# Flamingo-style block: selective scan, expert MLP and two attention stages

A Trainium2 kernel in raw Bass, and a series of changes to it. Each change is traced through the code, then its result is given.

The kernel runs a normalised selective-scan (Mamba) stage, a gated mixture-of-experts stage and two attention stages, each added into `x` by `residual` or `finish2`. Every engine has its own program, and semaphores such as `xdbl`, `w_ready` and `o_norm1` order all traffic between them; `link` makes an engine wait for its own last result. One SBUF tensor, `area`, is laid out anew for the scan, the expert stage and attention by resetting `used[0]`, so loads for one stage land on buffers of the stage before. The scan makes 2·16 trips in which the tensor engine spreads rows into PSUM, the scalar engine makes `dA`, gpsimd makes `dBu`, and the vector engine scans and multiplies. The eight PSUM banks and `xn` are reused in the same way throughout.

## The inputs

The reference program's inputs, by name, type and shape:

~~~text
x: float32 [4, 256, 256]
ctx_1024: float32 [4, 256, 128]
fside_BxSx2_0: float32 [4, 256, 2]
g_xattn: float32 [2]
g_ffn: float32 [2]
L0_xattn_in_proj_w: float32 [256, 128]
L0_xattn_conv_w: float32 [256, 1, 4]
L0_xattn_conv_b: float32 [256]
L0_xattn_x_proj_w: float32 [40, 256]
L0_xattn_dt_proj_w: float32 [256, 8]
L0_xattn_dt_proj_b: float32 [256]
L0_xattn_A_log: float32 [256, 16]
L0_xattn_D: float32 [256]
L0_ffn_gate_w: float32 [8, 256]
L0_ffn_gate_proj: float32 [8, 176, 256]
L0_ffn_up_proj: float32 [8, 176, 256]
L0_ffn_down_proj: float32 [8, 256, 176]
L1_xattn_Wq: float32 [256, 256]
L1_xattn_Wkv: float32 [128, 512]
L1_xattn_Wout: float32 [256, 256]
L1_xattn_bout: float32 [256]
L1_ffn_W_gate: float32 [16, 256]
L1_ffn_W_qkv: float32 [768, 256]
~~~

## The kernel

This version passes the check below. Parts that the changes do not touch are left out, as marked.

~~~python
from contextlib import ExitStack
import concourse.bass as bass
from concourse import mybir
F32 = mybir.dt.float32
BF16 = mybir.dt.bfloat16
I32 = mybir.dt.int32
ALU = mybir.AluOpType
ACT = mybir.ActivationFunctionType
AX = mybir.AxisListType
P = 128
B, L, C = 4, 256, 256
T = B * L // P
NT = B * L
CTX = 128
NS, RANK, KCONV = 16, 8, 4
E, FD = 8, 176
NF = E * FD // P
H1, D1 = 32, 8
H2, D2 = 16, 16
EPS = 1e-5
SMALL = 0.05
TWO_PI_HI = 6.28125
TWO_PI_LO = 2.0 * 3.141592653589793 - 6.28125
ROUND = 12582912.0
PI_IN = 3.1415925
def flamingo_program(nc, d, out):
    ctx = ExitStack()
    with ctx:
        def sb(name, shape, dt=F32):
            return ctx.enter_context(nc.sbuf_tensor(name, shape, dt))
        sems = {}
        def S(name):
            if name not in sems:
                sems[name] = ctx.enter_context(nc.semaphore(name))
            return sems[name]
        x = sb("x", [P, T, C])
        xn = sb("xn", [P, T, C])
        xnT = sb("xnT", [P, 2, NT])
        stats = sb("stats", [P, T, 6])
        mv = sb("mv", [P, T, 2])
# ... lines 41 to 62 left out
        ex8 = sb("ex8", [E, NF, P])
        k1T = sb("k1T", [P, 2, NT])
        k2T = sb("k2T", [P, 2, NT])
        vaug = sb("vaug", [P, T, H1, 32])
        cosT = sb("cosT", [P, NT])
        sinT = sb("sinT", [P, NT])
        area = sb("area", [P, 22000])
        used = [0]
        def part(shape, dt=F32, rows=P):
            n = 1
            for s in shape:
                n *= s
            w = n if dt != BF16 else n // 2
            a = area[0:rows, used[0]:used[0] + w]
            used[0] += w
            if dt != F32:
                a = a.bitcast(dt)
            if len(shape) == 2:
                a = a.rearrange("p (a b) -> p a b", a=shape[0])
# ... lines 82 to 84 left out
        wk1 = part([C]); wk2 = part([C]); wv = part([C]); win = part([C])
        ctxT = part([NT])
        xproj = part([2, 104]); dtw = part([C]); convw = part([2, KCONV]); convb = part([2])
        dtb = part([2]); negA = part([2, NS]); Dp = part([2])
        pos = part([T, 2]); ang = part([T, 8]); rnd = part([T, 8]); trig = part([T, 8])
        ecs = part([2, P], rows=8); csT = part([NT], rows=8)
        sel = part([2 * NS, P], BF16, rows=96)
        dsplit = part([NT], BF16, rows=96)
        zg = part([2, NT]); u = part([2, NT]); dt = part([2, NT]); w = part([2, NT])
        scan0 = used[0]
        xin = part([2, B * (L + 3)]); mid3 = part([NT], rows=P); conv = part([2, NT])
        midb = part([NT], BF16, rows=96); lob = part([NT], BF16, rows=96); hib = part([NT], BF16, rows=96)
        end0 = used[0]
        xp = xin.rearrange("p a (b l) -> p a b l", b=B)
        absx = xin[:, :, 0:NT]
        expx = conv
        used[0] = scan0
        dA = [part([NT]) for _ in range(2)]
        end0 = max(end0, used[0])
        used[0] = scan0
        dA = [part([NT]) for _ in range(2)]
        Bsb = [area[:, 0:NT], area[:, NT:2 * NT]]
        dBu = part([2, NT]); hst = part([2, NT])
        prod = xn[:, :, :].rearrange("p (a t) c -> p a (t c)", a=2)
        assert max(end0, used[0]) <= 22000, (end0, used[0])
        yT = xnT
        used[0] = 0
        gateT = part([2, E * FD]); upT = part([2, E * FD]); downT = part([NF, C])
        hid = part([NF, 512])
        sg = part([2, 512]); h1 = part([2, 512])
        rl = part([T, E]); i1 = part([T, E]); i2 = part([T, E]); tmp8 = part([T, E]); tw = part([T, E])
        m1 = part([T]); m2 = part([T]); mi = part([T]); w1 = part([T]); w2 = part([T]); twT = part([NT], rows=8)
        assert used[0] <= 22000, used[0]
        used[0] = 0
        qm = part([2, 4, NT])
        Pb = [part([4 * 256]) for _ in range(4)]
        osb = part([8, 256]); qr = part([2, NT]); attn = part([T, C])
        mx = part([T, 64]); mTb = part([NT], BF16, rows=64); rec = part([T, H1]); mlow = part([NT], rows=64)
        assert used[0] <= 22000, used[0]
        qm2 = qm[:, :, 0:2, :]
        ksT = k1T[:, 0, :]
        krep = attn[:, :, 0:P]
        kv = k2T[:, 0, 0:256]
        gl = rec
# ... lines 129 to 132 left out
        psum = ctx.enter_context(nc.psum_tensor("psum", [P, 8, 512], F32))
        def bank(i, n=1):
            return psum[:, i:i + n, :].rearrange("p a b -> p (a b)")
# ... lines 136 to 140 left out
        def _(sp):
            def load(dst, name, s):
                sp.dma_start(dst, d[name]).then_inc(S(s), 16)
            load(ctxT, "ctxT", "ld_in")
            load(win, "win", "ld_in")
            sp.dma_start(x[:, :, :], xt).then_inc(S("ld_x"), 16)
            load(pos, "pos", "ld_pos")
            for dst, name in ((convw, "convw"), (convb, "convb"), (xproj, "xproj"), (dtb, "dtb"),
                              (negA, "alog"), (Dp, "dp"), (gates[:, :], "gates"), (ident[:, :], "ident"), (ecs, "ecs"),
                              (sel, "sel"), (hm1[:, :], "hm1"), (hm2[:, :], "hm2"), (consts[:, :], "consts")):
                load(dst, name, "ld_small")
            sp.dma_start(dtw[96:104, :], d["dtw"]).then_inc(S("ld_small"), 16)
            for dst, name in ((wv, "wv"), (wk1, "wk1"), (wk2, "wk2")):
                load(dst, name, "ld_kv")
            for dst, name in ((identb[:, :], "identb"), (negsel[:, :, :], "negsel"), (maskA[:, :, :], "maskA"),
                              (maskB[:, :, :], "maskB"), (rank8[:, :], "rank8"), (rank16[:, :], "rank16"),
                              (wq1[:, :, :], "wq1"), (wq2[:, :, :], "wq2"), (wout[:, :, :], "wout"),
                              (bout[:, :], "bout"), (wqkv[:, :, :], "wqkv"), (wg16[:, :, :], "wg16"),
                              (wg8[:, :, :], "wg8"), (ex8[:, :, :], "ex8"), (onesr[:, :], "onesr")):
                load(dst, name, "ld_late")
            sp.wait_ge(S("mamba_done"), 1)
            for dst, name in ((gateT, "gateT"), (upT, "upT")):
                load(dst, name, "ld_moe")
            load(downT, "downT", "ld_down")
            for t in range(T // 2):
                sp.wait_ge(S("fin_ready"), t + 1)
                sp.dma_start(ot[:, 2 * t:2 * t + 2, :], x[:, 2 * t:2 * t + 2, :]).then_inc(S("stored"), 16)
            sp.wait_ge(S("stored"), 16 * (T // 2))
        @block.tensor
        def _(pe):
            def turn_tiles(src_of, at, ready, done):
                for t in range(T):
                    pe.wait_ge(S(ready), t + 1)
                    for k in range(2):
                        m = pe.transpose(psum[:, at + 2 * k + t // 4, P * (t % 4):P * (t % 4) + P],
                                         src_of(t, k), ident[:, :])
                    m.then_inc(S(done), 1)
# ... lines 178 to 188 left out
            pe.wait_ge(S("cs_copied"), 1)
            for i in range(2):
                for c in range(2):
                    m = pe.matmul(bank(6 - 2 * i + c), ecs[:, i, :], csT[:, 512 * c:512 * c + 512],
                                  start=True, stop=True)
                m.then_inc(S("cs_spread"), 1)
            pe.wait_ge(S("ld_kv"), 48)
            pe.wait_ge(S("cs_out"), 2)
            for t in range(T):
                m = pe.matmul(psum[:, 4 + t // 2, C * (t % 2):C * (t % 2) + C], ctxT[:, P * t:P * t + P], wv[:, :],
                              start=True, stop=True)
            m.then_inc(S("v_proj"), 1)
            pe.wait_ge(S("u_ready"), 2)
            pe.wait_ge(S("xin_copied"), 2)
            for c in range(2):
                for k in range(2):
                    m = pe.matmul(psum[0:104, c, :], xproj[:, k, :], u[:, k, 512 * c:512 * c + 512],
                                  start=(k == 0), stop=(k == 1))
            m.then_inc(S("xdbl"), 1)
            pe.wait_ge(S("v_out"), 4)
            for n, wk in enumerate((wk1, wk2)):
                if n:
                    pe.wait_ge(S("k_out"), 2)
                for k in range(2):
                    for c in range(2):
                        m = pe.matmul(bank(4 + 2 * k + c), wk[:, P * k:P * k + P], ctxT[:, 512 * c:512 * c + 512],
                                      start=True, stop=True)
                m.then_inc(S("k_proj"), 1)
                if n == 0:
# ... lines 218 to 223 left out
                    m.then_inc(S("dtpre"), 1)
            units = 2 * NS
            pe.wait_ge(S("split_done"), 1)
            pe.wait_ge(S("dtpre_read"), 4)
            pe.wait_ge(S("k_out"), 4)
            def spread(at, row):
                for c in range(2):
                    m = pe.matmul(bank(at + c), sel[:, row, :], dsplit[:, 512 * c:512 * c + 512],
                                  start=True, stop=True)
                return m
            def add_state(i):
                pe.wait_ge(S("prod_ready"), i + 1)
                if i == NS:
                    pe.wait_ge(S("y_taken"), 1)
                for c in range(2):
                    m = pe.matmul(bank(6 + c), ident[:, :], prod[:, i % 2, 512 * c:512 * c + 512],
                                  start=(i % NS == 0), stop=(i % NS == NS - 1))
                m.then_inc(S("y_sum"), 1)
            for i in range(units):
                n = i % NS
                if i >= 2:
                    pe.wait_ge(S("b_copied"), i - 1)
                spread(2 * (i % 2), n).then_inc(S("b_spread"), 1)
                if i >= 1:
                    pe.wait_ge(S("prod_ready"), i)
                spread(4, NS + n).then_inc(S("c_spread"), 1)
                if i >= 1:
                    add_state(i - 1)
            add_state(units - 1)
            pe.wait_ge(S("b_copied"), units)
            pe.wait_ge(S("y_gated"), 2)
            for t in range(T):
                for k in range(2):
                    m = pe.transpose(psum[:, t // 2, C * (t % 2) + P * k:C * (t % 2) + P * k + P],
                                     yT[:, k, P * t:P * t + P], ident[:, :])
                if t % 2:
                    m.then_inc(S("y_turned"), 1)
            pe.wait_ge(S("ld_late"), 16 * 15)
            pe.wait_ge(S("x1"), 4)
            turn_tiles(lambda t, k: xn[:, t, P * k:P * k + P], 0, "xn1", "n1_turned")
            pe.wait_ge(S("n1_out"), 4)
            for t in range(T):
# ... lines 266 to 283 left out
            def down(c):
                pe.wait_ge(S("hid_ready"), NF * (c + 1))
                if c:
                    pe.wait_ge(S("x2"), 2)
                for t in range(4):
                    for f in range(NF):
                        m = pe.matmul(psum[:, 6 + t // 2, C * (t % 2):C * (t % 2) + C],
                                      hid[:, f, P * t:P * t + P], downT[:, f, :],
                                      start=(f == 0), stop=(f == NF - 1))
                    if t % 2:
                        m.then_inc(S("down"), 1)
            for i in range(2 * NF):
# ... lines 296 to 298 left out
                if i >= 2:
                    pe.wait_ge(S("silu_done"), i - 1)
                    pe.wait_ge(S("gu_done"), i - 1)
                for n, wt in enumerate((gateT, upT)):
                    for k in range(2):
                        m = pe.matmul(bank(3 * (i % 2) + n), wt[:, k, P * f:P * f + P],
# ... lines 305 to 312 left out
            down(1)
            pe.wait_ge(S("x2"), 4)
            turn_tiles(lambda t, k: xn[:, t, P * k:P * k + P], 0, "xn2", "n2_turned")
            pe.wait_ge(S("n2_out"), 4)
            for n, wt in enumerate((wq1, wq2)):
                for k in range(2):
                    for c in range(2):
# ... lines 320 to 335 left out
            def turn_maxima(ready, done):
                pe.wait_ge(S(ready), 1)
                for t in range(T):
                    m = pe.transpose(psum[0:64, t // 4, P * (t % 4):P * (t % 4) + P], mx[:, t, :], ident[:, :])
                m.then_inc(S(done), 1)
            turn_maxima("mx_dup1", "mx_turned1")
            pe.wait_ge(S("m_split1"), 1)
            def weighted(tag, g, per, lhs_of, cols):
                pe.wait_ge(S("prob" + tag), 2 * g + 2)
                if g >= 2:
                    pe.wait_ge(S("o_copied" + tag), g - 1)
                for kt in range(2):
                    q0 = cols[kt]
                    for j in range(4):
                        n = 256 - q0
                        m = pe.matmul(psum[32 * j:32 * j + 32, 4 + g % 2, q0:256], lhs_of(g, kt, j),
                                      Pb[2 * (g % 2) + kt][:, n * j:n * j + n],
                                      start=(kt == 0), stop=(kt == 1), skip_group_check=True,
                                      tile_position=(0, 32 * j))
                m.then_inc(S("o_sum" + tag), 1)
            def turn_out(tag, b, per):
                pe.wait_ge(S("o_copied" + tag), per * (b + 1))
                for qt in range(2):
                    i = 2 * b + qt
                    if i >= 1:
                        pe.wait_ge(S("o_norm" + tag), i)
                    for g in range(per):
                        m = pe.transpose(psum[:, 6 + g // 4, P * (g % 4):P * (g % 4) + P],
                                         osb[:, g, P * qt:P * qt + P], ident[:, :])
                    m.then_inc(S("o_turned" + tag), 1)
            for g in range(B * 8):
# ... lines 367 to 376 left out
                                  skip_group_check=True)
                        for j in range(2):
                            m = pe.matmul(psum[:, o, 256 * j:256 * j + 256],
                                          negsel[:, 16 * half + 4 * rg + 2 * jj + j, :], mTb[:, L * b:L * b + L],
                                          start=False, stop=(j == 1), skip_group_check=True)
                    m.then_inc(S("lt1"), 1)
                if g >= 1:
                    weighted("1", g - 1, 8, lambda gg, k, j: vaug[:, 2 * (gg // 8) + k, 4 * (gg % 8) + j, :], (0, 0))
                    if g % 8 == 0:
                        turn_out("1", g // 8 - 1, 8)
            weighted("1", 4 * 8 - 1, 8, lambda gg, k, j: vaug[:, 2 * (gg // 8) + k, 4 * (gg % 8) + j, :], (0, 0))
            turn_out("1", 3, 8)
            turn_tiles(lambda t, k: attn[:, t, P * k:P * k + P], 0, "attn_ready", "attn_turned")
            pe.wait_ge(S("attnT_out"), 4)
            for t in range(T):
                dst = psum[:, 4 + t // 2, C * (t % 2):C * (t % 2) + C]
                if t == 4:
                    pe.wait_ge(S("o_norm1"), 8)
                for k in range(2):
                    pe.matmul(dst, xnT[:, k, P * t:P * t + P], wout[:, k, :], start=(k == 0), stop=False)
                m = pe.matmul(dst, onesr[:, :], bout[:, :], start=False, stop=True)
                if t % 2:
                    m.then_inc(S("proj1"), 1)
            pe.wait_ge(S("x3"), 4)
            turn_tiles(lambda t, k: xn[:, t, P * k:P * k + P], 0, "xn3", "n3_turned")
            pe.wait_ge(S("n3_out"), 4)
            for t in range(T):
# ... lines 404 to 443 left out
            pe.wait_ge(S("m_split2"), 1)
            va2_of = lambda gg, k, j: va2[:, 2 * (gg // 4) + k, :]
            for g in range(B * 4):
                b, g4 = g // 4, g % 4
# ... lines 448 to 473 left out
        def _(act):
            chain = [0]
            def link(ins):
                chain[0] += 1
                ins.then_inc(S("act_chain"), 1)
                act.wait_ge(S("act_chain"), chain[0])
            def rstd_of(n):
                act.wait_ge(S("mv"), n + 1)
                link(act.activation(lnv[:, :], mv[:, :, 1], ACT.Ln, bias=consts[:, 0:1]))
                act.activation(rstd[:, :], lnv[:, :], ACT.Exp, scale=-0.5).then_inc(S("rstd"), 1)
            def evacuate(turned, done):
                act.wait_ge(S(turned), 4)
                act.activation(xnT[:, 0, 0:512], bank(0), ACT.Copy).then_inc(S(done), 1)
                act.wait_ge(S(turned), 8)
                act.activation(xnT[:, 0, 512:1024], bank(1), ACT.Copy).then_inc(S(done), 1)
            act.wait_ge(S("inproj"), 1)
            act.wait_ge(S("xin_zero"), 1)
            for k in range(2):
                act.activation(xp[:, k, :, 3:3 + L], bank(2 * k, 2).rearrange("p (b l) -> p b l", b=B),
                               ACT.Copy).then_inc(S("xin_copied"), 1)
            act.wait_ge(S("ld_small"), 16 * 14)
            act.activation(tg[:, :], gates[:, :], ACT.Tanh).then_inc(S("tg"), 1)
            act.activation(negA, negA, ACT.Exp).then_inc(S("expA"), 1)
            rstd_of(0)
            act.wait_ge(S("ang_ready"), 1)
            act.activation(trig, ang, ACT.Sin).then_inc(S("trig_ready"), 1)
            act.wait_ge(S("cs_turned"), 1)
            act.activation(csT, psum[0:8, 4:6, :].rearrange("p a b -> p (a b)"), ACT.Copy).then_inc(S("cs_copied"), 1)
            for i, dst in enumerate((cosT, sinT)):
                act.wait_ge(S("cs_spread"), i + 1)
                act.activation(dst[:, :], bank(6 - 2 * i, 2), ACT.Copy).then_inc(S("cs_out"), 1)
            for k in range(2):
                act.wait_ge(S("conv_done"), k + 1)
                act.activation(u[:, k, :], conv[:, k, :], ACT.Silu, bias=convb[:, k:k + 1]).then_inc(S("u_ready"), 1)
            act.wait_ge(S("xn0"), T)
            for k in range(2):
                act.activation(zg[:, k, :].rearrange("p (b l) -> p b l", b=B), xn[:, k:T:2, :], ACT.Silu)\
                   .then_inc(S("z_out"), 1)
            act.wait_ge(S("xdbl"), 1)
            act.activation(mid3[96:104, :], psum[96:104, 0:2, :].rearrange("p a b -> p (a b)"), ACT.Copy)\
               .then_inc(S("dtlow"), 1)
            act.activation(hib, psum[0:96, 0:2, :].rearrange("p a b -> p (a b)"), ACT.Copy).then_inc(S("hi_ready"), 1)
            act.wait_ge(S("v_proj"), 1)
            act.wait_ge(S("vaug_ones"), 1)
            for n in range(4):
                act.activation(vaug[:, 2 * n:2 * n + 2, :, 0:D1],
                               bank(4 + n).rearrange("p (t h e) -> p t h e", t=2, h=H1), ACT.Copy)\
                   .then_inc(S("v_out"), 1)
            act.wait_ge(S("dtpre"), 1)
            for k in range(2):
                act.activation(absx[:, k, :], bank(2 * k, 2), ACT.Abs, bias=dtb[:, k:k + 1])\
                   .then_inc(S("dtpre_read"), 1)
                act.activation(dt[:, k, :], bank(2 * k, 2), ACT.Relu, bias=dtb[:, k:k + 1])\
                   .then_inc(S("dtpre_read"), 1)
            act.wait_ge(S("dtpre_read"), 3)
            for k in range(2):
                if k:
                    act.wait_ge(S("dtpre_read"), 4)
                link(act.activation(expx[:, k, :], absx[:, k, :], ACT.Exp, scale=-1.0))
                act.activation(w[:, k, :], expx[:, k, :], ACT.Ln, bias=consts[:, 1:2]).then_inc(S("ln_ready"), 1)
            for n, dst in enumerate((k1T, k2T)):
                act.wait_ge(S("k_proj"), n + 1)
                for k in range(2):
                    act.activation(dst[:, k, :], bank(4 + 2 * k, 2), ACT.Copy).then_inc(S("k_out"), 1)
            act.wait_ge(S("dt_ready"), 1)
            act.wait_ge(S("dA_zero"), 1)
            for i in range(2 * NS):
                k, n = i // NS, i % NS
                if k and n == 0:
                    act.wait_ge(S("dt_ready"), 2)
                act.wait_ge(S("b_spread"), i + 1)
                if i >= 2:
                    act.wait_ge(S("dBu_ready"), i - 1)
                act.activation(Bsb[i % 2], bank(2 * (i % 2), 2), ACT.Copy).then_inc(S("b_copied"), 1)
                if i >= 2:
                    act.wait_ge(S("scanned"), i - 1)
                act.activation(dA[i % 2].rearrange("p (b l) -> p b l", b=B)[:, :, 1:L],
                               dt[:, k, :].rearrange("p (b l) -> p b l", b=B)[:, :, 1:L], ACT.Exp,
                               scale=negA[:, k, n:n + 1]).then_inc(S("dA_ready"), 1)
            rstd_of(1)
            evacuate("n1_turned", "n1_out")
            act.wait_ge(S("m_diff"), 1)
            act.activation(w1, w2, ACT.Exp).then_inc(S("e2"), 1)
            for i in range(2 * NF):
                act.wait_ge(S("gate_up"), 2 * i + 1)
                if i >= 2:
                    act.wait_ge(S("gu_done"), i - 1)
                act.activation(sg[:, i % 2, :], bank(3 * (i % 2)), ACT.Silu).then_inc(S("silu_done"), 1)
            rstd_of(2)
            evacuate("n2_turned", "n2_out")
            for k in range(2):
                act.wait_ge(S("q_rotated"), k + 1)
                for j in range(2):
                    act.activation(qm[:, k, j, :], qr[:, k, :], ACT.Copy, scale=hm1[:, j:j + 1])\
                       .then_inc(S("q_masked"), 1)
            def low_part(n):
                act.wait_ge(S(f"mx_turned{n}"), 1)
                act.activation(mTb[0:64, :], psum[0:64, 0:2, :].rearrange("p a b -> p (a b)"), ACT.Copy)\
                   .then_inc(S(f"m_hi{n}"), 1)
            low_part(1)
            for i in range(2 * 8 * B):
# ... lines 575 to 578 left out
                act.activation(Pb[2 * (g % 2) + kt], bank(2 * (i % 2), 2), ACT.Exp, scale=float(D1) ** -0.5)\
                   .then_inc(S("prob1"), 1)
            evacuate("attn_turned", "attnT_out")
            rstd_of(3)
            evacuate("n3_turned", "n3_out")
# ... lines 584 to 603 left out
        def _(pool):
            pool.memset(vaug[:, :, :, :], 1.0).then_inc(S("vaug_ones"), 1)
            for i in range(2 * NS):
                k = i // NS
                if i % NS == 0:
                    pool.wait_ge(S("w_ready"), k + 1)
                pool.wait_ge(S("b_copied"), i + 1)
                if i >= 2:
# ... lines 612 to 627 left out
        def _(v):
            chain = [0]
            def link(ins):
                chain[0] += 1
                ins.then_inc(S("dve_chain"), 1)
                v.wait_ge(S("dve_chain"), chain[0])
            def norm_stats(n, tiles=range(T), ready=None):
                for t in range(T):
                    if ready:
                        v.wait_ge(S(ready), t // 2 + 1)
                    last = v.bn_stats(stats[:, t, :], x[:, t, :])
                link(last)
                for t in range(T):
                    last = v.bn_aggr(mv[:, t, :], stats[:, t, :])
                last.then_inc(S("mv"), 1)
            def norm_apply(n, name):
                v.wait_ge(S("rstd"), n + 1)
                for t in range(T):
                    v.tensor_scalar(xn[:, t, :], x[:, t, :], mv[:, t, 0:1], rstd[:, t:t + 1],
                                    ALU.subtract, ALU.mult).then_inc(S(name), 1)
            def evacuate(turned, done):
                v.wait_ge(S(turned), 4)
                v.tensor_copy(xnT[:, 1, 0:512], bank(2)).then_inc(S(done), 1)
                v.wait_ge(S(turned), 8)
                v.tensor_copy(xnT[:, 1, 512:1024], bank(3)).then_inc(S(done), 1)
# ... lines 653 to 673 left out
            for k in range(2):
                v.wait_ge(S("xin_copied"), k + 1)
                cv = conv[:, k, :].rearrange("p (b l) -> p b l", b=B)
                link(v.tensor_scalar(cv, xp[:, k, :, 0:L], convw[:, k, 0:1], None, ALU.mult))
# ... lines 678 to 683 left out
                if k == 0:
                    norm_apply(0, "xn0")
            v.wait_ge(S("expA"), 1)
            v.tensor_scalar(negA, negA, -1.0, None, ALU.mult).then_inc(S("negA"), 1)
            v.wait_ge(S("hi_ready"), 1)
            xd = psum[0:96, 0:2, :].rearrange("p a b -> p (a b)")
# ... lines 690 to 694 left out
            link(v.tensor_copy(lob, rest))
            v.tensor_copy(dsplit[0:32, :], hib[0:32, :])
            v.tensor_copy(dsplit[32:64, :], midb[32:64, :])
            v.tensor_copy(dsplit[64:96, :], lob[64:96, :]).then_inc(S("split_done"), 1)
            for k in range(2):
                v.wait_ge(S("ln_ready"), k + 1)
                e, s = expx[:, k, :], absx[:, k, :]
                link(v.tensor_scalar(s, e, 0.2, -0.25, ALU.mult, ALU.add))
                link(v.tensor_tensor(s, s, e, ALU.mult))
                link(v.scalar_tensor_tensor(s, s, 1.0 / 3.0, e, ALU.add, ALU.mult))
                link(v.scalar_tensor_tensor(s, s, -0.5, e, ALU.add, ALU.mult))
                link(v.scalar_tensor_tensor(s, s, 1.0, e, ALU.add, ALU.mult))
                small = xn[:, 0:4, :].rearrange("p a b -> p (a b)").bitcast(I32)
                if k == 0:
                    v.wait_ge(S("z_out"), 2)
                link(v.tensor_scalar(small, e, SMALL, None, ALU.is_lt))
                link(v.copy_predicated(w[:, k, :], small, s))
                link(v.tensor_tensor(dt[:, k, :], dt[:, k, :], w[:, k, :], ALU.add))
                v.tensor_tensor(w[:, k, :], dt[:, k, :], u[:, k, :], ALU.mult).then_inc(S("w_ready"), 1)
                if k == 0:
                    v.wait_ge(S("negA"), 1)
                    v.wait_ge(S("ln_ready"), 2)
                v.sem_inc(S("dt_ready"), 1)
            for i in range(2):
                last = v.memset(dA[i].rearrange("p (b l) -> p b l", b=B)[:, :, 0:1], 0.0)
            last.then_inc(S("dA_zero"), 1)
            v.wait_ge(S("k_out"), 4)
            def take_y(k):
                v.wait_ge(S("y_sum"), NS * (k + 1))
                v.scalar_tensor_tensor(yT[:, k, :], u[:, k, :], Dp[:, k:k + 1], bank(6, 2),
                                       ALU.mult, ALU.add).then_inc(S("y_taken"), 1)
                v.wait_ge(S("y_taken"), k + 1)
                v.tensor_tensor(yT[:, k, :], yT[:, k, :], zg[:, k, :], ALU.mult).then_inc(S("y_gated"), 1)
            for i in range(2 * NS):
                v.wait_ge(S("dA_ready"), i + 1)
                v.wait_ge(S("dBu_ready"), i + 1)
                v.tensor_tensor_scan(hst[:, i % 2, :], dA[i % 2], dBu[:, i % 2, :], 0.0, ALU.mult, ALU.add)\
                 .then_inc(S("scanned"), 1)
                if i == NS:
                    take_y(0)
                v.wait_ge(S("scanned"), i + 1)
                v.wait_ge(S("c_spread"), i + 1)
                if i >= 2:
                    v.wait_ge(S("y_sum"), i - 1)
                v.tensor_tensor(prod[:, i % 2, :], hst[:, i % 2, :], bank(4, 2), ALU.mult)\
                 .then_inc(S("prod_ready"), 1)
            take_y(1)
            v.wait_ge(S("y_gated"), 2)
            v.sem_inc(S("mamba_done"), 1)
            v.wait_ge(S("tg"), 1)
            def residual(n, turned, banks, gate, name, t0=0):
                for c in range(n):
                    v.wait_ge(S(turned), t0 // 2 + c + 1)
                    xs = x[:, t0 + 2 * c:t0 + 2 * c + 2, :].rearrange("p a b -> p (a b)")
                    v.scalar_tensor_tensor(xs, bank(banks + c), tg[:, gate:gate + 1], xs, ALU.mult, ALU.add)\
                     .then_inc(S(name), 1)
            residual(4, "y_turned", 0, 0, "x1")
            norm_stats(1, ready="x1")
            norm_apply(1, "xn1")
            evacuate("n1_turned", "n1_out")
            v.wait_ge(S("router"), 1)
            v.tensor_copy(rl, psum[:, 4, 0:T * E].rearrange("p (t e) -> p t e", t=T)).then_inc(S("router_read"), 1)
            v.wait_ge(S("router_read"), 1)
            def bc(a, n):
                return a.unsqueeze(2).to_broadcast([P, T, n])
            def first_best(val, m, ind, work, best, rank, n):
                link(v.tensor_reduce(m, val, AX.X, ALU.max))
                link(v.tensor_tensor(work, val, bc(m, n), ALU.is_equal))
                link(v.tensor_tensor(work, work, rank.unsqueeze(1).to_broadcast([P, T, n]), ALU.mult))
                link(v.tensor_reduce(best, work, AX.X, ALU.max))
                link(v.tensor_tensor(ind, work, bc(best, n), ALU.is_equal))
# ... lines 766 to 778 left out
            for i in range(2 * NF):
# ... lines 780 to 790 left out
                if i == NF:
                    residual(2, "down", 6, 2, "x2", 0)
            residual(2, "down", 6, 2, "x2", 4)
            norm_stats(2, ready="x2")
            norm_apply(2, "xn2")
            evacuate("n2_turned", "n2_out")
            for k in range(2):
                v.wait_ge(S("q_proj"), k + 1)
                v.tensor_tensor(qr[:, k, :], bank(2 * k, 2), cosT[:, :], ALU.mult)
                v.wait_ge(S("q_proj"), k + 3)
                tmp = attn[:, 4 * k:4 * k + 4, :].rearrange("p a b -> p (a b)")
                link(v.tensor_tensor(tmp, bank(4 + 2 * k, 2), sinT[:, :], ALU.mult))
                v.tensor_tensor(qr[:, k, :], qr[:, k, :], tmp, ALU.add).then_inc(S("q_rotated"), 1)
# ... lines 804 to 814 left out
            def split_maxima(n):
                v.tensor_copy(mx[:, :, 32:64], mx[:, :, 0:32]).then_inc(S(f"mx_dup{n}"), 1)
                v.wait_ge(S(f"m_hi{n}"), 1)
                link(v.tensor_tensor(mlow[32:64, :], psum[32:64, 0:2, :].rearrange("p a b -> p (a b)"),
                                     mTb[32:64, :], ALU.subtract))
                v.tensor_copy(mTb[32:64, :], mlow[32:64, :]).then_inc(S(f"m_split{n}"), 1)
            split_maxima(1)
            def heads_out(tag, per, finish):
                for g in range(B * per):
                    v.wait_ge(S("o_sum" + tag), g + 1)
                    if g >= per and g % per == 0:
                        v.wait_ge(S("o_turned" + tag), 2 * (g // per))
                    v.tensor_copy(osb[:, g % per, :], psum[:, 4 + g % 2, 0:256]).then_inc(S("o_copied" + tag), 1)
                    if g % per == per - 1:
                        for qt in range(2):
                            finish(2 * (g // per) + qt)
            def finish1(t):
                v.wait_ge(S("o_turned1"), t + 1)
                o = bank(6, 2).rearrange("p (h e) -> p h e", e=32)
                link(v.reciprocal(rec[:, t, :], o[:, :, D1]))
                v.tensor_tensor(attn[:, t, :].rearrange("p (h e) -> p h e", e=D1), o[:, :, 0:D1],
                                rec[:, t, :].unsqueeze(2).to_broadcast([P, H1, D1]), ALU.mult)\
                 .then_inc(S("o_norm1"), 1)
                v.sem_inc(S("attn_hint"), 1)
            heads_out("1", 8, finish1)
            v.wait_ge(S("o_norm1"), T)
            v.sem_inc(S("attn_ready"), T)
            evacuate("attn_turned", "attnT_out")
            residual(4, "proj1", 4, 1, "x3")
            norm_stats(3, ready="x3")
            norm_apply(3, "xn3")
            evacuate("n3_turned", "n3_out")
            v.wait_ge(S("gate_logit"), 1)
            link(v.tensor_copy(gl[:, :, 0:H2], psum[:, 4, 0:T * H2].rearrange("p (t e) -> p t e", t=T)))
            first_best(gl[:, :, 0:H2], gm[:, :], gi[:, :, :], gt[:, :, :], gs[:, :], rank16[:, :], H2)
            v.tensor_tensor(gt[:, :, :], gl[:, :, 0:H2], bc(gm[:, :], H2), ALU.subtract).then_inc(S("gdiff"), 1)
            v.wait_ge(S("gexp"), 1)
            link(v.tensor_reduce(gs[:, :], gt[:, :, :], AX.X, ALU.add))
            link(v.reciprocal(gm[:, :], gs[:, :]))
# ... lines 854 to 866 left out
                last = v.tensor_copy(krep[:, t, :].rearrange("p (r e) -> p r e", r=8),
                                     ksv[:, t, 0, :].unsqueeze(1).to_broadcast([P, 8, D2]))
            last.then_inc(S("krep_ready"), 1)
            v.memset(mx[:, :, 16:32], 0.0)
            for g in range(2 * T):
                t, half = g // 2, g % 2
                n = P * (t % 2 + 1)
                v.wait_ge(S("logit2"), g + 1)
                src = psum[:, 4 * (g % 2):4 * (g % 2) + 4, 0:2 * n].rearrange("p a (j k) -> p a j k", j=2)
                v.tensor_reduce(mx[:, t, 8 * half:8 * half + 8].rearrange("p (a j) -> p a j", a=4), src, AX.X, ALU.max).then_inc(S("max2"), 1)
            v.wait_ge(S("max2"), 2 * T)
            split_maxima(2)
            def finish2(t):
                v.wait_ge(S("o_turned2"), t + 1)
                o = bank(6).rearrange("p (h e) -> p h e", e=32)
                link(v.reciprocal(rec[:, t, 0:H2], o[:, :, D2]))
                f = fin[:, t % 2, :]
                v.tensor_tensor(f.rearrange("p (h e) -> p h e", e=D2), o[:, :, 0:D2],
                                rec[:, t, 0:H2].unsqueeze(2).to_broadcast([P, H2, D2]), ALU.mult)\
                 .then_inc(S("o_norm2"), 1)
                v.wait_ge(S("o_norm2"), t + 1)
                m = v.scalar_tensor_tensor(x[:, t, :], f, tg[:, 3:4], x[:, t, :], ALU.mult, ALU.add)
                if t % 2:
                    m.then_inc(S("fin_ready"), 1)
            heads_out("2", 4, finish2)
def kernel(**inputs):
# ... lines 893 to 899 left out
    def rows(w_t, k=2):
        return w_t.reshape(k, P, -1).transpose(1, 0, 2)
    a["x"] = g["x"]
    a["ctxT"] = g["ctx_1024"].reshape(NT, CTX).T
    a["win"] = g["L0_xattn_in_proj_w"].T
    a["pos"] = g["fside_BxSx2_0"].reshape(T, P, 2).transpose(1, 0, 2)
    a["convw"] = rows(g["L0_xattn_conv_w"].reshape(C, KCONV))
    a["convb"] = g["L0_xattn_conv_b"].reshape(2, P).T
    order = list(range(RANK, RANK + 2 * NS))
    a["xproj"] = rows(g["L0_xattn_x_proj_w"][order * 3 + list(range(RANK))].T)
    a["dtw"] = g["L0_xattn_dt_proj_w"].T
# ... lines 911 to 932 left out
    a["identb"] = np.eye(P, dtype=bf)
    sel = np.zeros((96, 2 * NS, P), bf)
    negsel = np.zeros((64, H1, P), bf)
    for n in range(32):
# ... lines 937 to 954 left out
    a["maskA"], a["maskB"] = mA, mB
    a["rank8"] = np.broadcast_to(np.arange(E, 0, -1, dtype=np.float32), (P, E))
    a["rank16"] = np.broadcast_to(np.arange(H2, 0, -1, dtype=np.float32), (P, H2))
    a["onesr"] = np.ones((1, P), np.float32)
    a["consts"] = np.broadcast_to(np.array([EPS, 1, 0, 0], np.float32), (P, 4))
    nc = bacc.Bacc("TRN2", target_bir_lowering=False, num_devices=1)
    arrays, d = {}, {}
    for name, v in a.items():
        v = np.ascontiguousarray(v)
        arrays["in_" + name] = v
        d[name] = nc.dram_tensor("in_" + name, v.shape, mybir.dt.from_np(v.dtype), kind="ExternalInput").ap()
    out = nc.dram_tensor("out_y", (B, L, C), F32, kind="ExternalOutput").ap()
    flamingo_program(nc, d, out)
    r = run(nc, [arrays], core_ids=[0])
    return r.results[0]["out_y"]
~~~

## The check

Each version is built for the chip and then run in the instruction-level simulator with its race detector on. The run must end, and the outputs must be finite and agree with the reference within bounds. A version can fail by a data race (a PSUM bank conflict among them), a semaphore race, a deadlock, NaN or inf, wrong values, a read of memory that it has not written, or a refusal by the build. The simulator fills memory that was never written with NaN and refuses most reads of bytes that still belong to an earlier tile.

## Change 1, to the kernel above

~~~diff
--- before.py
+++ after.py
@@ -158,7 +158,7 @@
                               (bout[:, :], "bout"), (wqkv[:, :, :], "wqkv"), (wg16[:, :, :], "wg16"),
                               (wg8[:, :, :], "wg8"), (ex8[:, :, :], "ex8"), (onesr[:, :], "onesr")):
                 load(dst, name, "ld_late")
-            sp.wait_ge(S("mamba_done"), 1)
+            sp.wait_ge(S("y_gated"), 2)
             for dst, name in ((gateT, "gateT"), (upT, "upT")):
                 load(dst, name, "ld_moe")
             load(downT, "downT", "ld_down")
@@ -386,7 +386,7 @@
                         turn_out("1", g // 8 - 1, 8)
             weighted("1", 4 * 8 - 1, 8, lambda gg, k, j: vaug[:, 2 * (gg // 8) + k, 4 * (gg % 8) + j, :], (0, 0))
             turn_out("1", 3, 8)
-            turn_tiles(lambda t, k: attn[:, t, P * k:P * k + P], 0, "attn_ready", "attn_turned")
+            turn_tiles(lambda t, k: attn[:, t, P * k:P * k + P], 0, "o_norm1", "attn_turned")
             pe.wait_ge(S("attnT_out"), 4)
             for t in range(T):
                 dst = psum[:, 4 + t // 2, C * (t % 2):C * (t % 2) + C]
@@ -535,12 +535,13 @@
                 act.wait_ge(S("k_proj"), n + 1)
                 for k in range(2):
                     act.activation(dst[:, k, :], bank(4 + 2 * k, 2), ACT.Copy).then_inc(S("k_out"), 1)
-            act.wait_ge(S("dt_ready"), 1)
+            act.wait_ge(S("w_ready"), 1)
+            act.wait_ge(S("negA"), 1)
             act.wait_ge(S("dA_zero"), 1)
             for i in range(2 * NS):
                 k, n = i // NS, i % NS
                 if k and n == 0:
-                    act.wait_ge(S("dt_ready"), 2)
+                    act.wait_ge(S("w_ready"), 2)
                 act.wait_ge(S("b_spread"), i + 1)
                 if i >= 2:
                     act.wait_ge(S("dBu_ready"), i - 1)
@@ -711,10 +712,6 @@
                 link(v.copy_predicated(w[:, k, :], small, s))
                 link(v.tensor_tensor(dt[:, k, :], dt[:, k, :], w[:, k, :], ALU.add))
                 v.tensor_tensor(w[:, k, :], dt[:, k, :], u[:, k, :], ALU.mult).then_inc(S("w_ready"), 1)
-                if k == 0:
-                    v.wait_ge(S("negA"), 1)
-                    v.wait_ge(S("ln_ready"), 2)
-                v.sem_inc(S("dt_ready"), 1)
             for i in range(2):
                 last = v.memset(dA[i].rearrange("p (b l) -> p b l", b=B)[:, :, 0:1], 0.0)
             last.then_inc(S("dA_zero"), 1)
@@ -739,8 +736,6 @@
                 v.tensor_tensor(prod[:, i % 2, :], hst[:, i % 2, :], bank(4, 2), ALU.mult)\
                  .then_inc(S("prod_ready"), 1)
             take_y(1)
-            v.wait_ge(S("y_gated"), 2)
-            v.sem_inc(S("mamba_done"), 1)
             v.wait_ge(S("tg"), 1)
             def residual(n, turned, banks, gate, name, t0=0):
                 for c in range(n):
@@ -835,10 +830,7 @@
                 v.tensor_tensor(attn[:, t, :].rearrange("p (h e) -> p h e", e=D1), o[:, :, 0:D1],
                                 rec[:, t, :].unsqueeze(2).to_broadcast([P, H1, D1]), ALU.mult)\
                  .then_inc(S("o_norm1"), 1)
-                v.sem_inc(S("attn_hint"), 1)
             heads_out("1", 8, finish1)
-            v.wait_ge(S("o_norm1"), T)
-            v.sem_inc(S("attn_ready"), T)
             evacuate("attn_turned", "attnT_out")
             residual(4, "proj1", 4, 1, "x3")
             norm_stats(3, ready="x3")
~~~

The change drops `mamba_done`, `dt_ready`, `attn_hint` and `attn_ready`, and has their waiters wait on `y_gated`, `w_ready` with `negA`, and `o_norm1` instead. Two things are to be checked: whether `w_ready`, `negA` and `dA_zero` together order every write of `dt` and `negA` and every use of the space under `dA` before the scan's exponentials, and whether `o_norm1` at `t + 1` means `attn[:, t, :]` is complete.

`dA` takes 2·1024 floats from `scan0`, inside `xin` with its 2·4·259 = 2072, whose alias `absx` is `s`. The vector engine's last use of `s` is `link(v.copy_predicated(w[:, k, :], small, s))`, and the linked add into `dt[:, k, :]` follows; both k pass these before the memsets that raise `dA_zero`. The scalar engine's `Exp` of `absx` is linked as well. The negation of `negA` carries its own increment, and `w_ready` reaches 1 and 2 behind each `dt` write. The memsets touch column `0:1`, the exponentials `1:L`. The first place holds.

`finish1(t)` starts on `o_turned1` at t + 1, and turn i of `turn_out` waits for `o_norm1` at i. The multiplies therefore finish one by one, and `o_norm1` at t + 1 means tiles 0 to t of `attn` are written.

`y_gated` reaches 2 on the last gating multiply, after `y_sum` at 32 and 32 trips that each waited for `dA_ready`, `dBu_ready` and `c_spread`. The expert weights land on finished space.

Verdict: it passes the check.

Result: the version passed the check.

## Change 2, to the kernel above

This one passes the check and is taken as given; some later changes start from it.

~~~diff
--- before.py
+++ after.py
@@ -162,6 +162,10 @@
             for dst, name in ((gateT, "gateT"), (upT, "upT")):
                 load(dst, name, "ld_moe")
             load(downT, "downT", "ld_down")
+            for n in (1,2,3):
+                sp.wait_ge(S(f"x{n}"), 4)
+                sp.dma_start(d[f"dbg{n}"], x[:, :, :]).then_inc(S(f"dbgs{n}"), 16)
+                sp.wait_ge(S(f"dbgs{n}"), 16)
             for t in range(T // 2):
                 sp.wait_ge(S("fin_ready"), t + 1)
                 sp.dma_start(ot[:, 2 * t:2 * t + 2, :], x[:, 2 * t:2 * t + 2, :]).then_inc(S("stored"), 16)
@@ -198,8 +202,10 @@
                 m = pe.matmul(psum[:, 4 + t // 2, C * (t % 2):C * (t % 2) + C], ctxT[:, P * t:P * t + P], wv[:, :],
                               start=True, stop=True)
             m.then_inc(S("v_proj"), 1)
+            pe.wait_ge(S("xin_copied"), 2)
+            turn_tiles(lambda t, k: xn[:, t, P * k:P * k + P], 0, "xn0", "z_turned")
             pe.wait_ge(S("u_ready"), 2)
-            pe.wait_ge(S("xin_copied"), 2)
+            pe.wait_ge(S("z_out"), 2)
             for c in range(2):
                 for k in range(2):
                     m = pe.matmul(psum[0:104, c, :], xproj[:, k, :], u[:, k, 512 * c:512 * c + 512],
@@ -706,7 +712,7 @@
                 link(v.scalar_tensor_tensor(s, s, 1.0, e, ALU.add, ALU.mult))
                 small = xn[:, 0:4, :].rearrange("p a b -> p (a b)").bitcast(I32)
                 if k == 0:
-                    v.wait_ge(S("z_out"), 2)
+                    v.wait_ge(S("z_turned"), 8)
                 link(v.tensor_scalar(small, e, SMALL, None, ALU.is_lt))
                 link(v.copy_predicated(w[:, k, :], small, s))
                 link(v.tensor_tensor(dt[:, k, :], dt[:, k, :], w[:, k, :], ALU.add))
@@ -743,6 +749,8 @@
             v.sem_inc(S("mamba_done"), 1)
             v.wait_ge(S("tg"), 1)
             def residual(n, turned, banks, gate, name, t0=0):
+                if name == "x2" and t0==0: v.wait_ge(S("dbgs1"),16)
+                if name == "x3": v.wait_ge(S("dbgs2"),16)
                 for c in range(n):
                     v.wait_ge(S(turned), t0 // 2 + c + 1)
                     xs = x[:, t0 + 2 * c:t0 + 2 * c + 2, :].rearrange("p a b -> p (a b)")
@@ -876,6 +884,7 @@
                 v.tensor_reduce(mx[:, t, 8 * half:8 * half + 8].rearrange("p (a j) -> p a j", a=4), src, AX.X, ALU.max).then_inc(S("max2"), 1)
             v.wait_ge(S("max2"), 2 * T)
             split_maxima(2)
+            v.wait_ge(S("dbgs3"),16)
             def finish2(t):
                 v.wait_ge(S("o_turned2"), t + 1)
                 o = bank(6).rearrange("p (h e) -> p h e", e=32)
@@ -964,6 +973,7 @@
         arrays["in_" + name] = v
         d[name] = nc.dram_tensor("in_" + name, v.shape, mybir.dt.from_np(v.dtype), kind="ExternalInput").ap()
     out = nc.dram_tensor("out_y", (B, L, C), F32, kind="ExternalOutput").ap()
+    for n in (1,2,3): d[f"dbg{n}"]=nc.dram_tensor(f"dbg{n}", (P,T,C), F32, kind="ExternalOutput").ap()
     flamingo_program(nc, d, out)
     r = run(nc, [arrays], core_ids=[0])
     return r.results[0]["out_y"]
~~~

## Change 3, on top of change 2

~~~diff
--- before.py
+++ after.py
@@ -511,10 +511,9 @@
             for k in range(2):
                 act.wait_ge(S("conv_done"), k + 1)
                 act.activation(u[:, k, :], conv[:, k, :], ACT.Silu, bias=convb[:, k:k + 1]).then_inc(S("u_ready"), 1)
-            act.wait_ge(S("xn0"), T)
-            for k in range(2):
-                act.activation(zg[:, k, :].rearrange("p (b l) -> p b l", b=B), xn[:, k:T:2, :], ACT.Silu)\
-                   .then_inc(S("z_out"), 1)
+            act.wait_ge(S("z_turned"), 8)
+            for k in range(2):
+                act.activation(zg[:, k, :], bank(2 * k, 2), ACT.Silu).then_inc(S("z_out"), 1)
             act.wait_ge(S("xdbl"), 1)
             act.activation(mid3[96:104, :], psum[96:104, 0:2, :].rearrange("p a b -> p (a b)"), ACT.Copy)\
                .then_inc(S("dtlow"), 1)
~~~

The change computes `zg` from the transposed tiles in PSUM, after `z_turned` reaches 8, instead of from strided tiles of `xn`. Two things are to be checked: whether `bank(2 * k, 2)` holds, element for element, the values that `xn[:, k:T:2, :]` gave to `zg[:, k, :]`, and whether banks 0 to 3 stay untouched by other writers until `z_out` reaches 2.

The old code set `zg[p, k, 256*b + c]` from `xn[p, 2*b + k, c]`: partition p is a token row of tile 2b + k, and c is the channel. `turn_tiles` puts the transpose of `xn[:, t, P * k:P * k + P]` at `psum[:, 2 * k + t // 4, P * (t % 4):...]`, so column j = 128·t + q of `bank(2 * k, 2)` holds `xn[q, t, 128*k + p]` on partition p.

With j = 256·b + c, t is 2b + c // 128 and q is c % 128. The new value is token c, channel 128·k + p, where the old one was token 128·k + p, channel c. For k = 0, b = 0, p = 0, c = 1 the old code reads `xn[0, 0, 1]` and the new one `xn[1, 0, 0]`. L and C are both 256, so the shapes agree and nothing refuses the swap.

The banks themselves are safe: the tensor engine waits for `z_out` at 2 before the `xproj` matmuls write banks 0 and 1. `take_y` then multiplies `yT` by a gate transposed within each batch, and the wrong product goes through `x1` into the output.

Verdict: it gives wrong values.

Result: the version gave wrong values.

~~~text
output 0 (4, 256, 256): relative error 1.433e+00 (under 2e-2 is asked for); farthest at (3, 71, 239): 7084.6962890625 for -540.4617309570312
~~~

## Change 4, on top of change 1

~~~diff
--- before.py
+++ after.py
@@ -198,8 +198,10 @@
                 m = pe.matmul(psum[:, 4 + t // 2, C * (t % 2):C * (t % 2) + C], ctxT[:, P * t:P * t + P], wv[:, :],
                               start=True, stop=True)
             m.then_inc(S("v_proj"), 1)
+            pe.wait_ge(S("xin_copied"), 2)
+            turn_tiles(lambda t, k: xn[:, t, P * k:P * k + P], 0, "xn0", "z_turned")
             pe.wait_ge(S("u_ready"), 2)
-            pe.wait_ge(S("xin_copied"), 2)
+            pe.wait_ge(S("z_out"), 2)
             for c in range(2):
                 for k in range(2):
                     m = pe.matmul(psum[0:104, c, :], xproj[:, k, :], u[:, k, 512 * c:512 * c + 512],
@@ -386,7 +388,7 @@
                         turn_out("1", g // 8 - 1, 8)
             weighted("1", 4 * 8 - 1, 8, lambda gg, k, j: vaug[:, 2 * (gg // 8) + k, 4 * (gg % 8) + j, :], (0, 0))
             turn_out("1", 3, 8)
-            turn_tiles(lambda t, k: attn[:, t, P * k:P * k + P], 0, "o_norm1", "attn_turned")
+            turn_tiles(lambda t, k: attn[:, t, P * k:P * k + P], 0, "attn_ready", "attn_turned")
             pe.wait_ge(S("attnT_out"), 4)
             for t in range(T):
                 dst = psum[:, 4 + t // 2, C * (t % 2):C * (t % 2) + C]
@@ -830,7 +832,10 @@
                 v.tensor_tensor(attn[:, t, :].rearrange("p (h e) -> p h e", e=D1), o[:, :, 0:D1],
                                 rec[:, t, :].unsqueeze(2).to_broadcast([P, H1, D1]), ALU.mult)\
                  .then_inc(S("o_norm1"), 1)
+                v.sem_inc(S("attn_hint"), 1)
             heads_out("1", 8, finish1)
+            v.wait_ge(S("o_norm1"), T)
+            v.sem_inc(S("attn_ready"), T)
             evacuate("attn_turned", "attnT_out")
             residual(4, "proj1", 4, 1, "x3")
             norm_stats(3, ready="x3")
~~~

The change adds tensor-engine transposes of `xn` into banks 0 to 3 and a `z_out` wait before the `xproj` matmuls, and restores `attn_hint` and `attn_ready`. Two things are to be checked: whether the new reads of `xn` finish before the vector engine writes `small` over it, and whether `attn_ready` reaches `T` only after all of `attn` is written, without a circular wait.

The 16 new transposes read `xn` and stand on the tensor engine before the `xproj` matmuls. Matmuls there complete in program order (the Trainium skill, "TensorE: Matmul & The Clock Gate"), so `xdbl` at 1 means the transposes are over. The scalar engine waits for `xdbl` before `hib` raises `hi_ready`, and the vector engine waits for `hi_ready` before the loop with `small`. It also waits for `z_out` at 2 there, which covers the scalar engine's reads. Banks 0 to 3 were emptied at `xin_copied` 2. The `z_out` wait closes no circle: the scalar engine needs `xn0` at 8 and `conv_done` for it, and nothing from `xdbl`.

`finish1` runs for t = 0 to 7 and raises `o_norm1` eight times, once per tile of `attn`. The vector engine waits for `o_norm1` at T = 8, then adds 8 to `attn_ready`, which meets all eight waits of `turn_tiles` at t + 1. The eight `o_turned1` that `finish1` needs come from `turn_out` calls ahead of that `turn_tiles` on the tensor engine. `attn_hint` is counted up beside them and orders nothing here.

Verdict: it passes the check.

Result: the version passed the check.

## Change 5, on top of change 2

~~~diff
--- before.py
+++ after.py
@@ -158,7 +158,7 @@
                               (bout[:, :], "bout"), (wqkv[:, :, :], "wqkv"), (wg16[:, :, :], "wg16"),
                               (wg8[:, :, :], "wg8"), (ex8[:, :, :], "ex8"), (onesr[:, :], "onesr")):
                 load(dst, name, "ld_late")
-            sp.wait_ge(S("mamba_done"), 1)
+            sp.wait_ge(S("y_gated"), 2)
             for dst, name in ((gateT, "gateT"), (upT, "upT")):
                 load(dst, name, "ld_moe")
             load(downT, "downT", "ld_down")
@@ -511,10 +511,9 @@
             for k in range(2):
                 act.wait_ge(S("conv_done"), k + 1)
                 act.activation(u[:, k, :], conv[:, k, :], ACT.Silu, bias=convb[:, k:k + 1]).then_inc(S("u_ready"), 1)
-            act.wait_ge(S("xn0"), T)
-            for k in range(2):
-                act.activation(zg[:, k, :].rearrange("p (b l) -> p b l", b=B), xn[:, k:T:2, :], ACT.Silu)\
-                   .then_inc(S("z_out"), 1)
+            act.wait_ge(S("z_turned"), 8)
+            for k in range(2):
+                act.activation(zg[:, k, :], bank(2 * k, 2), ACT.Silu).then_inc(S("z_out"), 1)
             act.wait_ge(S("xdbl"), 1)
             act.activation(mid3[96:104, :], psum[96:104, 0:2, :].rearrange("p a b -> p (a b)"), ACT.Copy)\
                .then_inc(S("dtlow"), 1)
@@ -974,6 +973,9 @@
         d[name] = nc.dram_tensor("in_" + name, v.shape, mybir.dt.from_np(v.dtype), kind="ExternalInput").ap()
     out = nc.dram_tensor("out_y", (B, L, C), F32, kind="ExternalOutput").ap()
     for n in (1,2,3): d[f"dbg{n}"]=nc.dram_tensor(f"dbg{n}", (P,T,C), F32, kind="ExternalOutput").ap()
+    for n in range(4): d[f"m{n}"]=nc.dram_tensor(f"m{n}", (P,2,NT), F32, kind="ExternalOutput").ap()
+    d["m4"]=nc.dram_tensor("m4", (96,NT), BF16, kind="ExternalOutput").ap()
+    d["m5"]=nc.dram_tensor("m5", (P,2,NS), F32, kind="ExternalOutput").ap()
     flamingo_program(nc, d, out)
     r = run(nc, [arrays], core_ids=[0])
     return r.results[0]["out_y"]
~~~

The change starts the MoE weight loads on `y_gated` at 2, computes `zg` from the transposed tiles in PSUM, and declares outputs `m0` to `m5`. Two things are to be checked: whether `y_gated` at 2 means all earlier uses of the `area` space under the loaded weights are finished, and whether `bank(2 * k, 2)` holds the values, in order, that `zg[:, k, :]` took from `xn[:, k:T:2, :]`.

`y_gated` reaches 2 on the gating multiply of `take_y(1)`, which waits for `y_sum` at 32. Before it the vector engine has made 32 trips, each behind `dA_ready`, `dBu_ready` and `c_spread` at i + 1, so the readers of `Bsb`, `negA`, `sel` and `dsplit` are finished. The multiply is itself the last reader of `zg`, and its increment comes on completion. The weight loads may start there.

`zg[p, k, 256*b + c]` used to take `xn[p, 2*b + k, c]`. `turn_tiles` transposes `xn[:, t, P * k:P * k + P]` into columns 128·t to 128·t + 127 of `bank(2 * k, 2)`, so partition p, column 128·t + q holds `xn[q, t, 128*k + p]`. At column 256·b + c that is token c, channel 128·k + p; the old value is token 128·k + p, channel c. At k = 0, b = 0, p = 5, c = 0 the old code reads `xn[5, 0, 0]` and the new one `xn[0, 0, 5]`.

Token and channel change places in every batch, and with L = C = 256 no shape objects. `take_y` multiplies by this gate, so `x1` and the returned `out_y` are wrong.

Verdict: it gives wrong values.

Result: the version gave wrong values.

~~~text
output 0 (4, 256, 256): relative error 1.433e+00 (under 2e-2 is asked for); farthest at (3, 71, 239): 7084.69091796875 for -540.4609985351562
~~~
